# A change to a kernel

A Trainium2 kernel in raw Bass. Each change is traced through the code before it is run; then its result is given, and at the end why.

## The inputs

From the reference program:

~~~python
kernel_name = 'mk_early_fusion_d2_tok_img768_r4_2fb372'
~~~

The reference program's inputs, by name, type and shape:

~~~text
x: float32 [32, 96, 96, 3]
txt: float32 [32, 77, 192]
L0_tok_gamma: float32 [3840]
L0_tok_beta: float32 [3840]
L0_tok_W: float32 [3840, 192]
L0_tok_b: float32 [192]
L0_attn_w_qkv: float32 [576, 192]
L0_attn_w_proj: float32 [192, 192]
L0_attn_b_proj: float32 [192]
L0_ffn_v_w: float32 [192]
L0_ffn_v_b: float32 []
L0_ffn_gate_w: float32 [192, 8]
L0_ffn_gate_b: float32 [8]
L0_ffn_w1: float32 [8, 192, 768]
L0_ffn_b1: float32 [8, 768]
L0_ffn_w2: float32 [8, 768, 192]
L0_ffn_b2: float32 [8, 192]
L0_ffn_out_w: float32 [2, 192]
L0_ffn_out_b: float32 [192]
L0_ffn_bk_scale: float32 [192]
L1_attn_w_qkv: float32 [576, 192]
L1_attn_w_proj: float32 [192, 192]
L1_attn_b_proj: float32 [192]
L1_ffn_Wr: float32 [192, 8]
L1_ffn_W1: float32 [8, 192, 768]
L1_ffn_b1: float32 [8, 768]
L1_ffn_W2: float32 [8, 768, 192]
L1_ffn_b2: float32 [8, 192]
~~~

## The kernel

This version passes the check below. Parts that the changes do not touch are left out, as marked.

~~~python
from contextlib import ExitStack
import concourse.bass as bass
from concourse import mybir
F32 = mybir.dt.float32
F32R = mybir.dt.float32r
BF16 = mybir.dt.bfloat16
I32 = mybir.dt.int32
U32 = mybir.dt.uint32
ALU = mybir.AluOpType
ACT = mybir.ActivationFunctionType
AX = mybir.AxisListType
P = 128
S = 32
# ... lines 14 to 16 left out
T = NPATCH + NTXT
N = S * T
D = 192
HD = D // 2
HEADS, DH = 12, 16
G, R = 3, 4
E, F = 8, 768
FC = F // P
NF = PATCH * PATCH * SHIFTS * CH
NPIX = PATCH * PATCH * CH + 4 * PATCH * CH
KP = 120
NK = NPIX // KP
NTOK = S * NPATCH // P
TILES = 2 * N // P + E
# ... lines 31 to 34 left out
C_EYE, C_TRI, C_ONE, C_IOTA, C_REV = 0, 128, 256, 384, 512
# ... lines 36 to 49 left out
class Idx:
# ... lines 51 to 61 left out
    def turn(self):
        q = self.c // self.U
        return q if isinstance(self.m, int) and self.m == 0 else self.m + q
    def live(self, n):
        return not (isinstance(self.m, int) and self.m == 0) or 0 <= self.c < n
    def first(self, n):
        return isinstance(self.m, int) and self.m == 0 and self.c < n
# ... lines 69 to 79 left out
def fusion_kernel(nc, ins, out):
    with ExitStack() as ctx:
# ... lines 82 to 86 left out
        def sem(name):
            if name not in sems:
                sems[name] = ctx.enter_context(nc.semaphore(name))
            return sems[name]
# ... lines 91 to 94 left out
        ps = ctx.enter_context(nc.psum_tensor("ps", [P, 8, 512], F32))
        cst = sb("cst", [P, C_END])
        eye = cst[:, C_EYE:C_EYE + P]
# ... lines 98 to 106 left out
        wpr = sb("wpr", [HD, 2, D])
# ... lines 108 to 116 left out
        with ExitStack() as early:
# ... lines 118 to 122 left out
            mult = tb("mult", [P, NPIX])
# ... lines 124 to 133 left out
        UA = 4
        bst = [sb(f"bst{i}", [T, 6]) for i in range(2)]
        bs2 = [sb(f"bs2{i}", [T, 6]) for i in range(2)]
        mv1 = [sb(f"mv1{i}", [T, 4]) for i in range(2)]
        mv2 = [sb(f"mv2{i}", [T, 4]) for i in range(2)]
# ... lines 139 to 141 left out
        hb = [sb(f"hb{i}", [T, D]) for i in range(2)]
        h2 = [sb(f"h2{i}", [T, D]) for i in range(UA)]
        x2 = [sb(f"x2{i}", [T, ROW]) for i in range(UA)]
        x2T = [sb(f"x2T{i}", [HD + 1, 2, T]) for i in range(2)]
        psc = sb("psc", [T, D])
        wprb = sb("wprb", [P, G, D], BF16)
# ... lines 148 to 156 left out
        with ExitStack() as mid:
            def ab(name, shape, dt=F32):
                return mid.enter_context(nc.sbuf_tensor(name, shape, dt))
            qT = [ab(f"qT{i}", [P, G, 2, T]) for i in range(2)]
            kT = [ab(f"kT{i}", [P, G, 2, T]) for i in range(2)]
# ... lines 162 to 169 stand in the diff
        with ExitStack() as mid:
            key = ab("key", [T, S, E])
# ... lines 172 to 214 left out
            wap = ab("wap", [P, G, D])
        with ExitStack() as mid:
# ... lines 217 to 223 stand in the diff
                             "a_v a_vc a_pj a_g a_gc a_xc a_oc".split(), S)
        left |= dict.fromkeys("a_mvr a_nvr a_x2c a_qc a_s a_sub".split(), 2 * S)
        left |= dict.fromkeys([f"st_{x}{p}" for x in "hx" for p in range(UA)], 16 * (S // UA))
        left |= dict(a_yp=0, r_gap=1, r_cnt=1, r_exp=1, r_l=2 * S // CK, r_h=3 * (2 * S // CK), r_oh=2 * S // CK)
# ... lines 228 to 230 left out
        def seen(eng, name, L, count):
            eng.wait_ge(sem(name), count + left[name] if L else count)
        def at(tile, i, n, width=None):
# ... lines 234 to 237 left out
        def tok_sync(e):
            load(e, cst[:, :], ins["consts"], "consts")
            load(e, gam[:, :, :, :], ins["tok_gb"], "gam_in")
            load(e, tokb[:, :], ins["L0_tok_b"].unsqueeze(0), "gam_in")
            load(e, mult[:, :], ins["mult"], "mult_in")
# ... lines 243 to 256 left out
        def tok_pool(e):
# ... lines 258 to 261 left out
            def step(k):
                i = k + 2
                if i.live(NTOK):
                    mu = tmu[i.par]
                    e.wait_ge(sem("tk_var"), i.val + 1)
                    e.tensor_tensor(mu[:, 2:3], mu[:, 1:2], epst[:, 0:1], ALU.add).then_inc(sem("tk_rs"), 1)
# ... lines 268 to 270 left out
        def tok_vector(e):
# ... lines 272 to 274 left out
            def weights():
                e.wait_ge(sem("gam_in"), 32)
                for s in range(SHIFTS):
                    e.wait_ge(sem(f"wsh_in{s}"), 16)
                    for k in range(NK):
                        if s == 0:
                            e.tensor_scalar(weff[:, k, :], wsh[:, s, k, :], gam[:, 0, s, k:k + 1], None,
                                            ALU.mult).then_inc(sem("weff"), 1)
                        else:
                            e.wait_ge(sem("weff"), (s - 1) * NK + k + 1)
                            e.scalar_tensor_tensor(out=weff[:, k, :], in0=wsh[:, s, k, :],
                                                   scalar=gam[:, 0, s, k:k + 1], in1=weff[:, k, :],
                                                   op0=ALU.mult, op1=ALU.add).then_inc(sem("weff"), 1)
                e.wait_ge(sem("beta_w"), 1)
                e.tensor_tensor(brow[:, :], ps[0:1, 7, 0:D], tokb[:, :], ALU.add).then_inc(sem("brow"), 1)
                e.wait_ge(sem("beta_b"), 1)
                e.tensor_copy(tbias[:, :], ps[:, 7, 0:D]).then_inc(sem("tbias"), 1)
            def centre(i):
                mu = tmu[i.par]
                e.wait_ge(sem(f"pix_in{i.par}"), 16 * (i.turn + 1))
                if not i.first(UT):
                    e.wait_ge(sem("tk_T"), i.val - 2)
                e.tensor_tensor_reduce(cen[i.par][:, :], pix[i.par][:, :], mult[:, :], 1.0 / NF, 0.0,
                                       ALU.mult, ALU.add, mu[:, 0:1]).then_inc(sem("tk_mu"), 1)
# ... lines 299 to 301 left out
            def step(k):
# ... lines 303 to 316 left out
                if i.live(NTOK):
                    e.wait_ge(sem("tk_sq"), i.val + 1)
                    e.tensor_tensor_reduce(sq[:, :], sq[:, :], mult[:, :], 1.0 / NF, 0.0,
                                           ALU.mult, ALU.add, tmu[i.par][:, 1:2]).then_inc(sem("tk_var"), 1)
                i = k
                if i.live(NTOK):
# ... lines 323 to 327 left out
                    if not i.first(UT):
                        e.wait_ge(sem(f"tok_st{i.par}"), 16 * i.turn)
                    e.scalar_tensor_tensor(out=tout[i.par][:, :], in0=ps[:, 6, 0:D], scalar=tmu[i.par][:, 3:4],
                                           in1=tbias[:, :], op0=ALU.mult, op1=ALU.add).then_inc(sem("tk_out"), 1)
            steps(e, step, **TOK)
        def tok_scalar(e):
            def step(k):
# ... lines 335 to 341 left out
                if i.live(NTOK):
# ... lines 343 to 345 left out
                    e.copy(zT[i.par][:, 0:NK // 2, :],
                           ps[0:KP, 2 * i.par, :].rearrange("p (k t) -> p k t", t=P)).then_inc(sem("tk_za"), 1)
            steps(e, step, **TOK)
        def tok_tensor(e):
            e.wait_ge(sem("consts"), 16)
            def beta():
                e.wait_ge(sem("gam_in"), 32)
                for s in range(SHIFTS):
                    e.wait_ge(sem(f"wsh_in{s}"), 16)
                    for k in range(NK):
                        mm = e.matmul(ps[0:1, 7, 0:D], gam[:, 1, s, k:k + 1], wsh[:, s, k, :],
                                      start=(s == 0 and k == 0), stop=(s == SHIFTS - 1 and k == NK - 1))
                mm.then_inc(sem("beta_w"), 1)
# ... lines 359 to 361 left out
            def step(k):
                i = k + 1
                if i.live(NTOK):
# ... lines 365 to 368 left out
                    for c in range(NK):
                        mm = e.transpose(ps[0:KP, 2 * i.par + c // 4, (c % 4) * P:(c % 4 + 1) * P],
                                         cen[i.par][:, c * KP:(c + 1) * KP], eye)
                    mm.then_inc(sem("tk_T"), 1)
                i = k
                if i.live(NTOK):
# ... lines 375 to 381 left out
                    for c in range(NK):
                        mm = e.matmul(ps[:, 6, 0:D], zT[i.par][:, c, :], weff[:, c, :],
                                      start=(c == 0), stop=(c == NK - 1))
# ... lines 385 to 391 stand in the diff
                for p in range(UT):
                    e.wait_ge(sem(f"tok_st{p}"), 16 * (NTOK // UT))
# ... lines 394 to 399 left out
                load(e, wpr[:, :, :], ins["wpr0"], "w_in0")
# ... lines 401 to 420 left out
            def step(k):
                i = k
                if i.live(S):
                    seen(e, "a_h2", L, i.val + 1)
                    load(e, acc_d[L][bass.ds(i.val * T, T), :], h2[i.par][:, :], f"st_h{i.par}")
# ... lines 426 to 430 left out
        def att_pool(e, L):
            if L == 0:
# ... lines 433 to 436 left out
                for p in range(UA):
# ... lines 438 to 440 left out
                e.wait_ge(sem("x2_set"), UA)
                for p in range(UA):
# ... lines 443 to 448 left out
            def rstd(m, mv, i):
                seen(e, m, L, i.val + 1)
                e.tensor_tensor(mv[0:T, 2:3], mv[0:T, 1:2], epst[0:T, 1:2], ALU.add).then_inc(sem(m + "r"), 1)
# ... lines 452 to 457 stand in the diff
                    if not i.first(2):
                        seen(e, "a_h2", L, i.val - 1)
                    e.tensor_tensor(hb[i.par % 2][:, :], at(H, i, D), bpr[:, :], ALU.add).then_inc(sem("a_hb"), 1)
# ... lines 461 to 469 stand in the diff
        def qk_tile(L, j):
            if L == 0:
                return (qT, kT)[j.c % 2][j.c // 2 % 2]
            return (qTb, kTb)[j.c % 2][j.c // 2 % 2]
        def att_vector(e, L):
            if L == 0:
                e.wait_ge(sem("x2_set"), 2 * UA)
# ... lines 477 to 481 left out
                e.tensor_tensor(wql[:, :, :, :], wqr[:, :, :, :], wqh[:, :, :, :], ALU.subtract).then_inc(sem("wl"), 1)
                e.tensor_tensor(wvl[:, :, :], wvr[:, :, :], wvh[:, :, :], ALU.subtract).then_inc(sem("wl"), 1)
# ... lines 484 to 489 stand in the diff
                    mv = mv1[i.par % 2]
                    seen(e, "a_mvr", L, 2 * i.val + 2)
                    if not i.first(2):
                        seen(e, "a_xT", L, i.val - 1)
                    e.tensor_scalar(xn[i.par % 2][:, :], at(H, i, D), mv[:, 0:1], mv[:, 3:4],
                                    ALU.subtract, ALU.mult).then_inc(sem("a_ln"), 1)
                i = k + 6
                if i.live(S):
# ... lines 498 to 515 stand in the diff
                    mv = mv2[i.par % 2]
                    seen(e, "a_nvr", L, 2 * i.val + 2)
                    if not i.first(UA):
                        seen(e, f"st_x{i.par}", L, 16 * i.turn)
                        seen(e, "a_x2T", L, i.val - 3)
                    e.tensor_scalar(x2[i.par][:, 0:D], h2[i.par][:, :], mv[:, 0:1], mv[:, 3:4],
                                    ALU.subtract, ALU.mult).then_inc(sem("a_x2"), 1)
# ... lines 523 to 532 left out
                    else:
                        e.tensor_scalar(vb[i.par % 2][:, :, 0:DH], src, 0.0, 0.5,
                                        ALU.is_ge, ALU.subtract).then_inc(sem("a_vc"), 1)
# ... lines 536 to 541 stand in the diff
                    if not j.first(UA):
                        seen(e, "a_s", L, 2 * (j.val - 2))
# ... lines 544 to 549 stand in the diff
                    seen(e, "a_aT", L, i.val + 1)
                    e.reciprocal(rs[:, :], av[:, :, DH]).then_inc(sem("a_rc"), 1)
                    seen(e, "a_rc", L, i.val + 1)
                    if not i.first(1):
                        seen(e, "a_oT", L, i.val)
                    e.tensor_tensor(on[:, :, :], av[:, :, 0:DH], rs[:, :].unsqueeze(2).broadcast_to([T, HEADS, DH]),
                                    ALU.mult).then_inc(sem("a_on"), 1)
# ... lines 557 to 563 stand in the diff
                    seen(e, "a_xc", L, i.val + 1)
# ... lines 565 to 592 stand in the diff
                e.wait_ge(sem("w_in0"), 80)
                e.copy(wqh[:, :, :, :], wqr[:, :, :, :]).then_inc(sem("wh"), 1)
                e.copy(wvh[:, :, :], wvr[:, :, :]).then_inc(sem("wh"), 1)
            else:
                prepare_scalar(e)
            def step(k):
                def exp(h):
# ... lines 600 to 606 stand in the diff
                    seen(e, "a_av", L, i.val + 1)
                    if L == 0:
                        if not i.first(1):
                            seen(e, "a_aT", L, i.val)
                        e.copy(avT[:, :], ps[:, 6, 0:G * T]).then_inc(sem("a_ac"), 1)
                    else:
                        if not i.first(1):
                            seen(e, "a_pj", L, i.val)
                        e.copy(oTb[:, :, :], ps[:, 6, 0:G * T].rearrange("p (g t) -> p g t", g=G)
                               ).then_inc(sem("a_oc"), 1)
                exp(1)
# ... lines 618 to 624 stand in the diff
                    seen(e, "a_qm", L, j.val + 1)
                    if not j.first(UA):
                        seen(e, "a_s", L, 2 * (j.val - 2))
                    scale = 1.0 if j.c % 2 else DH ** -0.5
                    for b, gs in ((4, slice(0, 2)), (5, slice(2, 3))):
                        e.mul(qk_tile(L, j)[:, gs, :, :], part_view(b), scale).then_inc(sem("a_qc"), 1)
                i = k + -1
                if i.live(S):
# ... lines 633 to 636 left out
                    e.copy(x2T[i.par % 2][0:HD, 0, :], src[0:HD, 0, :]).then_inc(sem("a_x2c"), 1)
                    e.copy(x2T[i.par % 2][:, 1, :], src[0:HD + 1, 1, :]).then_inc(sem("a_x2c"), 1)
                i = k + 5
                if i.live(S):
                    seen(e, "a_xT", L, i.val + 1)
                    if not i.first(UA):
                        seen(e, "a_v", L, i.val - 2)
                    e.copy(xTh[i.c // 2 % 2][0:HD, :, i.c % 2, :], ps[0:HD, 4, 0:2 * T].rearrange("p (c t) -> p c t", c=2)
                           ).then_inc(sem("a_xc"), 1)
                i = k
                if i.live(S) and L == 0:
                    seen(e, "a_oT", L, i.val + 1)
                    if not i.first(1):
                        seen(e, "a_pj", L, i.val)
                    e.copy(oT[:, :, :], ps[0:HD, 6, 0:2 * T].rearrange("p (c t) -> p c t", c=2)).then_inc(sem("a_oc"), 1)
            steps(e, step, **ATT)
        def att_tensor(e, L):
# ... lines 654 to 660 left out
            dh = 32 if L == 0 else DH
            passes = ((0, 0), (0, 1), (1, 0)) if L == 0 else ((0, 0), (0, 1))
            wq_, wv_, x_ = (wqh, wql), (wvh, wvl), (xTh, xTl)
            def turn(k, h):
# ... lines 665 to 689 stand in the diff
                if i.live(S):
                    seen(e, "a_vc", L, i.val + 1)
                    if not i.first(1):
                        seen(e, "a_oc", L, i.val)
                    if L == 0:
                        seen(e, "a_pa", L, i.val + 1)
                        seen(e, "a_pd", L, i.val + 1)
                    else:
                        seen(e, "a_sub", L, 2 * i.val + 2)
# ... lines 699 to 705 stand in the diff
                i = k + 2
                if i.live(S):
# ... lines 708 to 713 left out
                    for c in range(2):
                        for a, b in passes:
                            n_ -= 1
                            mm = e.matmul(ps[0:T, 7, 0:D], x_[b][i.c // 2 % 2][:, c, i.c % 2, :], wv_[a][:, c, :],
# ... lines 718 to 723 stand in the diff
                    for g in range(G):
                        mm = e.transpose(ps[0:T, 6, g * P:(g + 1) * P], avT[:, g * T:(g + 1) * T], eye)
                    mm.then_inc(sem("a_aT"), 1)
                j = k + 3
# ... lines 728 to 737 stand in the diff
                        n_ = 0
                        for c in range(2):
                            for a, b in passes:
                                mm = e.matmul(ps[:, 4 + g // 2, g % 2 * 2 * T:(g % 2 + 1) * 2 * T],
# ... lines 742 to 745 left out
                    mm.then_inc(sem("a_qm"), 1)
                turn(k, 1)
                i = k + -1
                if i.live(S):
# ... lines 750 to 752 left out
                    e.transpose(ps[0:HD, 7, 0:T], x2[i.par][:, 0:HD], eye[0:T, 0:T])
                    e.transpose(ps[0:HD + 1, 7, T:2 * T], x2[i.par][:, HD:D + 1],
                                eye[0:T, 0:T]).then_inc(sem("a_x2T"), 1)
                i = k + 5
                if i.live(S):
                    seen(e, "a_ln", L, i.val + 1)
                    if (k + 3).live(S):
                        seen(e, "a_qc", L, 2 * (k.val + 4))
                    elif not i.first(1):
                        seen(e, "a_xl", L, i.val)
                    e.transpose(ps[0:HD, 4, 0:T], xn[i.par % 2][:, 0:HD], eye[0:T, 0:T])
                    e.transpose(ps[0:HD, 4, T:2 * T], xn[i.par % 2][:, HD:D], eye[0:T, 0:T]).then_inc(sem("a_xT"), 1)
                i = k
                if i.live(S) and L == 0:
                    seen(e, "a_on", L, i.val + 1)
                    o = on[:, :, :].rearrange("n h d -> n (h d)")
                    e.transpose(ps[0:HD, 6, 0:T], o[:, 0:HD], eye[0:T, 0:T])
                    e.transpose(ps[0:HD, 6, T:2 * T], o[:, HD:D], eye[0:T, 0:T]).then_inc(sem("a_oT"), 1)
                i = k + -1
                if i.live(S):
                    seen(e, "a_x2c", L, 2 * i.val + 2)
                    for c in range(2):
                        kk = HD + c
# ... lines 776 to 794 stand in the diff
            e.activation(waq[:, :, :], wqr[0:HD, :, :, :].rearrange("p c j o -> p c (j o)"), ACT.Abs).then_inc(sem("wabs"), 1)
            e.activation(wav[:, :, :], wvr[0:HD, :, :], ACT.Abs).then_inc(sem("wabs"), 1)
            e.activation(wap[:, :, :], wraw[:, :, :], ACT.Abs).then_inc(sem("wabs"), 1)
        def prepare_tensor(e):
# ... lines 799 to 806 left out
            for g in range(G):
                mm = e.matmul(ps[0:T, 3, 0:D], cst[:, C_ONE:C_ONE + T], wap[:, g, :], start=(g == 0), stop=(g == G - 1))
            mm.then_inc(sem("abs_sum"), 1)
# ... lines 810 to 814 left out
            for i in range(S):
                if i % 2 == 0 and i >= 4:
                    e.wait_ge(sem("sp_add"), i // 2 - 1)
                mm = e.matmul(ps[0:T, 4 + i // 2 % 2, (i % 2) * D:(i % 2 + 1) * D], fT[:, i * T:(i + 1) * T],
                              spg[:, :], start=True, stop=True)
                if i % 2:
                    mm.then_inc(sem("sp_mm"), 1)
        def prepare_vector(e):
# ... lines 823 to 833 left out
            chained(e.tensor_tensor(f[0], fw[:, :, 0], bw[:, ::-1, 0], ALU.add))
            chained(e.tensor_tensor(f[0], f[0], av[:, :, 0], ALU.subtract))
            chained(e.tensor_tensor(f[0], f[0], alt, ALU.mult))
            chained(e.tensor_tensor(f[1], fw[:, :, 1], bw[:, ::-1, 1], ALU.add))
            chained(e.tensor_tensor(f[1], f[1], av[:, :, 1], ALU.subtract))
            chained(e.tensor_tensor(f[2], f[0], f[0], ALU.mult))
            chained(e.tensor_tensor(f[3], f[1], f[1], ALU.mult))
            chained(e.tensor_tensor(f[2], f[2], f[3], ALU.add))
            chained(e.reciprocal(f[4], f[2]))
            chained(e.tensor_tensor(f[5], f[0], f[4], ALU.mult))
            chained(e.scalar_tensor_tensor(out=f[6], in0=f[1], scalar=-1.0, in1=f[4], op0=ALU.mult, op1=ALU.mult))
# ... lines 845 to 850 left out
            for c in range(2):
                two = lambda w: w[:, c, :, :].rearrange("p (b j) o -> p b (j o)", b=2)
                e.scalar_tensor_tensor(out=two(wqh), in0=ps[:, 0:2, 0:G * P], scalar=0.0, in1=two(wqr),
                                       op0=ALU.is_gt, op1=ALU.mult).then_inc(sem("signs"), 1)
                e.scalar_tensor_tensor(out=wvh[:, c, :], in0=ps[:, 2, 0:D], scalar=0.0, in1=wvr[:, c, :],
                                       op0=ALU.is_gt, op1=ALU.mult).then_inc(sem("signs"), 1)
            e.tensor_scalar(wprb[:, :, :], wraw[:, :, :], 0.0, 0.5, ALU.is_ge, ALU.subtract).then_inc(sem("signs"), 1)
            e.tensor_scalar(psc[:, :], ps[0:T, 3, 0:D], 4.0 / D, None, ALU.mult).then_inc(sem("psc"), 1)
            e.wait_ge(sem("sp_in"), 32)
            e.tensor_tensor(spg[:, :], spw[:, :], bks[:, :], ALU.mult).then_inc(sem("spg"), 1)
            e.wait_ge(sem("h_in1"), 16)
            for j in range(S // 2):
                hj = H[:, 2 * j * D:2 * (j + 1) * D]
                e.wait_ge(sem("sp_mm"), j + 1)
                e.tensor_tensor(hj, hj, ps[0:T, 4 + j % 2, 0:2 * D], ALU.add).then_inc(sem("sp_add"), 1)
            e.wait_ge(sem("sp_add"), S // 2)
            e.wait_ge(sem("psc"), 1)
            e.wait_ge(sem("vb_set"), 2)
        KB = 2 * S
        def route_vector(e, L):
# ... lines 871 to 875 left out
            def bc(x, axis, shape):
                return x.unsqueeze(axis).broadcast_to(shape)
# ... lines 878 to 884 left out
            for c in range(2):
                chained(e.tensor_reduce(top[c][:, :], lg2[:, :, :], AX.X, ALU.max))
                chained(e.tensor_tensor(key[:, :, :], lg2[:, :, :], bc(top[c][:, :], 2, TSE), ALU.is_equal))
                chained(e.tensor_tensor(key[:, :, :], key[:, :, :], keys, ALU.mult))
                chained(e.tensor_reduce(kmx[c][:, :], key[:, :, :], AX.X, ALU.max))
                chained(e.tensor_tensor(sel[c][:, :, :], keys, bc(kmx[c][:, :], 2, TSE), ALU.is_equal))
                if c == 0:
                    chained(e.scalar_tensor_tensor(out=lg2[:, :, :], in0=sel[0][:, :, :], scalar=-3e38,
                                                   in1=lg2[:, :, :], op0=ALU.mult, op1=ALU.add))
            chained(e.tensor_tensor(msk[:, :, :].rearrange("t e s -> t s e"), sel[0][:, :, :], sel[1][:, :, :], ALU.add))
# ... lines 895 to 899 left out
            chained(e.tensor_tensor_scan(inc2, cst[0:T, C_RST:C_RST + E * S], total, 0.0, ALU.mult, ALU.add))
            chained(e.tensor_tensor(ceil[:, :, :], bc(incl[:, :, S - 1], 2, [T, E, NCEIL]),
                                    bc(cst[0:T, C_CEIL:C_CEIL + NCEIL], 1, [T, E, NCEIL]), ALU.is_gt))
            chained(e.tensor_reduce(cnt[:, 0, :], ceil[:, :, :], AX.X, ALU.add))
            chained(e.tensor_tensor_scan(cnt[:, 1, :], cst[0:T, C_ONE:C_ONE + E], cnt[:, 0, :], 0.0, ALU.mult, ALU.add))
            chained(e.tensor_tensor(cnt[:, 2, :], cnt[:, 1, :], cnt[:, 0, :], ALU.subtract))
            chained(e.tensor_scalar(cnt[:, 3, :], cnt[:, 2, :], float(P), None, ALU.mult))
            pos2 = pos[:, :, :].rearrange("t e s -> t (e s)")
            chained(e.tensor_tensor(pos2, inc2, total, ALU.subtract))
            chained(e.tensor_tensor(pos2, pos2, within, ALU.add))
            chained(e.tensor_tensor(pos[:, :, :], pos[:, :, :], bc(cnt[:, 3, :], 2, TES), ALU.add))
            for c in range(2):
                chained(e.tensor_tensor(key[:, :, :], sel[c][:, :, :], pos[:, :, :].rearrange("t e s -> t s e"), ALU.mult))
                chained(e.tensor_reduce(slot[:, c, :], key[:, :, :], AX.X, ALU.add))
# ... lines 914 to 919 left out
            chained(e.tensor_reduce(etf[:, :], et[:, :, :], AX.X, ALU.add))
            chained(e.tensor_scalar(eti[:, :], etf[:, :], float(E - 1), None, ALU.min))
            seen(e, "r_exp", L, 1)
            chained(e.tensor_scalar(wts[:, 2, :], wts[:, 1, :], 1.0, None, ALU.add))
            chained(e.reciprocal(wts[:, 2, :], wts[:, 2, :]))
            chained(e.tensor_tensor(wts[:, 3, :], wts[:, 1, :], wts[:, 2, :], ALU.mult))
            chained(e.tensor_tensor(comb[:, :, :], sel[0][:, :, :], bc(wts[:, 2, :], 2, TSE), ALU.mult))
            chained(e.tensor_tensor(cmb2[:, :, :], sel[1][:, :, :], bc(wts[:, 3, :], 2, TSE), ALU.mult))
            chained(e.tensor_tensor(comb[:, :, :], comb[:, :, :], cmb2[:, :, :], ALU.add))
            for c in range(KB // CK):
                p = c % 2
                ksl = slice(c * CK, (c + 1) * CK)
# ... lines 932 to 940 left out
                e.tensor_scalar(oht[p][:, :, 0, :], ohh[:, :, :], cst[0:T, C_P1:C_P1 + 1], None,
                                ALU.mult).then_inc(sem("r_h"), 1)
                b0 = C_IOB + (c * CK) % S
                e.tensor_tensor(oht[p][:, :, 1, :], ohh[:, :, :], bc(cst[0:T, b0:b0 + CK], 2, [T, CK, TILES]),
                                ALU.mult).then_inc(sem("r_h"), 1)
# ... lines 946 to 948 left out
            chained(e.scalar_tensor_tensor(out=tid[:, :], in0=tks[:, 1, :], scalar=float(T), in1=tks[:, 0, :],
                                           op0=ALU.mult, op1=ALU.add))
            chained(e.tensor_tensor(gidx[:, :], tid[:, :], used[:, :], ALU.subtract))
            chained(e.tensor_scalar(used[:, :], used[:, :], -UNUSED - 1.0, float(UNUSED), ALU.mult, ALU.add))
            chained(e.tensor_tensor(sidx[:, :], tid[:, :], used[:, :], ALU.add))
            return seq[0]
        def route_tensor(e, L):
# ... lines 956 to 964 left out
            for c in range(KB // CK):
                seen(e, "r_l", L, c + 1)
                seen(e, "r_h", L, 3 * c + 3)
                for q in range(CK):
                    j = c * CK + q
                    mm = e.matmul(ps[:, 5, 0:2 * TILES], ohl[c % 2][:, q, :],
                                  oht[c % 2][:, q, :, :].rearrange("t a j -> t (a j)"),
                                  start=(j == 0), stop=(j == KB - 1))
                mm.then_inc(sem("r_oh"), 1)
        def route_scalar(e, L):
            seen(e, "r_gap", L, 1)
            e.activation(wts[:, 1, :], wts[:, 0, :], ACT.Exp).then_inc(sem("r_exp"), 1)
# ... lines 977 to 982 left out
        def exp_pool(e, L):
# ... lines 984 to 1002 left out
            def step(k):
# ... lines 1004 to 1010 left out
                e.indirect_dma_start(out=acc_d[L], out_offset=bass.IndirectOffsetOnAxis(ap=scur[i.par][:, :], axis=0),
                                     in_=yw[i.par][:, :], in_offset=None, bounds_check=bound, oob_is_err=False,
                                     compute_op=ALU.add).then_inc(sem("m_sc"), 16)
# ... lines 1014 to 1025 left out
        def exp_tensor(e, L):
            e.wait_ge(sem(f"r_dve{L}"), ROUTE_ALL[L])
            e.wait_ge(sem(f"we_in{L}"), 48)
            def step(k):
                i = k
                if i.live(TILES):
                    seen(e, "m_act", L, 2 * i.val + 2)
                    for c in range(FC):
                        mm = e.transpose(ps[:, 2 + c // 3, (c % 3) * P:(c % 3 + 1) * P], hact[:, c * P:(c + 1) * P], eye)
                    mm.then_inc(sem("m_hT"), 1)
                i = k + 2
                if i.live(TILES):
# ... lines 1038 to 1041 left out
                    e.transpose(ps[0:HD + 1, 5, P:2 * P], xg[i.par][:, HD:D + 1], eye).then_inc(sem("m_xT"), 1)
                i = k + 1
                if i.live(TILES):
                    ex = expert_of(e, i)
                    seen(e, "m_xc", L, 2 * i.val + 2)
                    for b in range(2):
                        for c in range(2):
                            kk = HD + c
                            w = w1[0:kk, c, bass.ds(ex * F + b * (F // 2), F // 2)]
                            mm = e.matmul(ps[:, b, 0:F // 2], xgT[i.par][0:kk, c, :], w, start=(c == 0), stop=(c == 1))
                        mm.then_inc(sem("m_up"), 1)
                i = k
                if i.live(TILES):
# ... lines 1055 to 1060 left out
                    for c in range(FC):
                        mm = e.matmul(ps[:, 4, 0:D], hTs[:, c, :], w2f[:, bass.ds(ex * (FC * D) + c * D, D)],
                                      start=(c == 0), stop=(c == FC - 1))
                    mm.then_inc(sem("m_dn"), 1)
            steps(e, step, **EXP)
        def exp_scalar(e, L):
            func = ACT.Gelu_apprx_tanh if L == 0 else ACT.Relu
            def step(k):
                i = k
                if i.live(TILES):
# ... lines 1071 to 1073 left out
                    e.copy(hTs[:, 0:3, :], ps[:, 2, 0:3 * P].rearrange("p (c t) -> p c t", c=3)).then_inc(sem("m_hc"), 1)
                i = k + 2
                if i.live(TILES):
# ... lines 1077 to 1080 left out
                    e.copy(xgT[i.par][0:HD, 0, :], src[0:HD, 0, :]).then_inc(sem("m_xc"), 1)
                    e.copy(xgT[i.par][:, 1, :], src[0:HD + 1, 1, :]).then_inc(sem("m_xc"), 1)
# ... lines 1083 to 1091 left out
        def exp_vector(e, L):
# ... lines 1093 to 1103 left out
            def chain(k, u):
# ... lines 1105 to 1113 left out
                e.scalar_tensor_tensor(out=b[:, :], in0=a[:, :], scalar=nrm[:, 1:2], in1=avec[:, bass.ds(2 * t, 2)],
                                       op0=ALU.mult, op1=ALU.add).then_inc(sem("chain"), 1)
                e.wait_ge(sem("chain"), done + 3)
                e.tensor_copy(xy[:, bass.ds(2 * t, 2)], b[:, :]).then_inc(sem("chain"), 1)
            def step(k, with_chain):
# ... lines 1119 to 1128 left out
                e.tensor_tensor(yb[:, :], ps[:, 4, 0:D], b2[:, bass.ds(ex * D, D)], ALU.add).then_inc(sem("m_y"), 1)
# ... lines 1130 to 1132 left out
                e.tensor_scalar(yw[i.par][:, :], yb[:, :], xg[i.par][:, bass.ds(ex + (D + 1), 1)], None,
                                ALU.mult).then_inc(sem("m_yw"), 1)
# ... lines 1135 to 1202 left out
def _layout(a):
# ... lines 1204 to 1223 left out
    one = np.ones((q * q * SHIFTS * CH, 1), np.int64)
    m = spread(one)[..., 0]
    out["mult"] = np.tile((m > 0).sum(0).astype(np.float32)[None], (P, 1))
# ... lines 1227 to 1229 left out
    for L in range(2):
# ... lines 1231 to 1281 left out
~~~

## The check

Each version is built for the chip and then run in the instruction-level simulator with its race detector on. The run must end, and the outputs must be finite and agree with the reference within bounds. A version can fail by a data race, a semaphore race, a deadlock, NaN or inf, wrong values, a read of memory that it has not written, or a refusal by the build. The simulator fills memory that was never written with NaN and refuses most reads of bytes that still belong to an earlier tile. The race detector takes semaphore waits and drains, with what follows from them, as order. Queue order serves between TensorE's matmuls and transposes, except in the row-tile case below; on another engine it does not order a compute instruction's write after an earlier compute instruction's read, whatever the distance. It also counts as data races, when nothing orders them, two engines on one PSUM bank and 32-partition quadrant, reads included; two matmuls from different row tiles of one tiling mode into one bank and quadrant; and two Pool instructions in which different Q7 cores both read or both write the same 16 partitions, the cores being counted from each operand's start partition. A wait on an engine's compute instruction covers its earlier compute instructions. Most reads of SBUF or PSUM bytes last written under another tensor's name are refused, padding included.

## Change 1, to the kernel above

~~~diff
--- before.py
+++ after.py
@@ -162,8 +162,8 @@
             vv = [ab(f"vv{i}", [T, HEADS, 2 * DH]) for i in range(2)]
             avT = ab("avT", [P, G * T])
             mx = ab("mx", [T, HEADS])
-            pr = ab("pr", [T, R, G, T])
-            pT = ab("pT", [T, R, G, T])
+            pr = ab("pr", [T, G, R, T])
+            pT = ab("pT", [T, G, R, T])
             rs = ab("rs", [T, HEADS])
             on = ab("on", [T, HEADS, DH])
             oT = ab("oT", [HD, 2, T])
@@ -217,7 +217,7 @@
             qTb = [ab(f"qTb{i}", [P, G, 2, T], BF16) for i in range(2)]
             kTb = [ab(f"kTb{i}", [P, G, 2, T], BF16) for i in range(2)]
             vb = [ab(f"vb{i}", [T, HEADS, 2 * DH], BF16) for i in range(2)]
-            binq = [ab(f"binq{i}", [T, R, G, T], BF16) for i in range(2)]
+            binq = [ab(f"binq{i}", [T, G, R, T], BF16) for i in range(2)]
             oTb = ab("oTb", [P, G, T], BF16)
             ypr = ab("ypr", [T, D])
         left = dict.fromkeys("a_h2 a_x2 a_ln a_hb a_bs a_mv a_cs a_nv a_x2T a_xT a_av a_xl a_qm "
@@ -385,7 +385,7 @@
                     mm.then_inc(sem("tk_mm"), 1)
             steps(e, step, **TOK)
         ATT = dict(first=-6, last=S, whole=(4, S - 7), U=UA)
-        HALVES = (slice(0, R // 2), slice(R // 2, R))
+        PARTS = (slice(0, 2), slice(2, G))
         def att_sync(e, L):
             if L == 0:
                 e.wait_ge(sem("tk_out"), NTOK)
@@ -452,6 +452,9 @@
                 seen(e, m + "r", L, 2 * i.val + 1)
                 e.tensor_tensor(mv[0:T, 3:4], mv[0:T, 2:3], nhalf[0:T], ALU.pow).then_inc(sem(m + "r"), 1)
             def step(k):
+                i = k + 6
+                if i.live(S):
+                    rstd("a_mv", mv1[i.par % 2], i)
                 i = k + 1
                 if i.live(S):
                     seen(e, "a_ln", L, i.val + 1)
@@ -461,9 +464,6 @@
                 i = k
                 if i.live(S):
                     rstd("a_nv", mv2[i.par % 2], i)
-                i = k + 6
-                if i.live(S):
-                    rstd("a_mv", mv1[i.par % 2], i)
             steps(e, step, **ATT)
         def part_view(b):
             return (ps[:, 4, 0:4 * T] if b == 4 else ps[:, 5, 0:2 * T]).rearrange("p (g i t) -> p g i t", i=2, t=T)
@@ -484,6 +484,22 @@
             else:
                 prepare_vector(e)
             e.wait_ge(sem(f"h_in{L}"), 32 if L == 0 else 16)
+            def residual(k):
+                i = k
+                if i.live(S):
+                    seen(e, "a_pj", L, i.val + 1)
+                    seen(e, "a_hb", L, i.val + 1)
+                    if not i.first(UA):
+                        seen(e, f"st_h{i.par}", L, 16 * i.turn)
+                    y = ps[0:T, 3, 0:D]
+                    if L == 1:
+                        e.tensor_tensor(ypr[:, :], y, psc[:, :], ALU.mult).then_inc(sem("a_yp"), 1)
+                        seen(e, "a_yp", L, i.val + 1)
+                        y = ypr[:, :]
+                    e.tensor_tensor(h2[i.par][:, :], y, hb[i.par % 2][:, :], ALU.add).then_inc(sem("a_h2"), 1)
+                    seen(e, "a_h2", L, i.val + 1)
+                    e.bn_stats(bs2[i.par % 2][:, :], h2[i.par][:, :]).then_inc(sem("a_cs"), 1)
+                    seen(e, "a_cs", L, i.val + 1)
             def step(k):
                 i = k + 5
                 if i.live(S):
@@ -498,18 +514,18 @@
                     e.bn_stats(bst[i.par % 2][:, :], at(H, i, D)).then_inc(sem("a_bs"), 1)
                 i = k + 1
                 if i.live(S) and L == 0:
-                    for h, rr in enumerate(HALVES):
-                        sc = ps[0:T, rr, 0:G * T].rearrange("n r (g m) -> n r g m", g=G)
-                        mx3 = mx[:, :].rearrange("n (r g) -> n r g", r=R)[:, rr, :]
+                    for h, gs in enumerate(PARTS):
+                        sc = ps[0:T, gs, 0:R * T].rearrange("n g (r m) -> n g r m", r=R)
+                        mx3 = mx[:, :].rearrange("n (g r) -> n g r", g=G)[:, gs, :]
                         seen(e, "a_s", L, 2 * i.val + h + 1)
                         e.tensor_reduce(mx3, sc, AX.X, ALU.max).then_inc(sem("a_mx"), 1)
                         seen(e, "a_mx", L, 2 * i.val + h + 1)
-                        e.tensor_tensor(pr[:, rr, :, :], sc, mx3.unsqueeze(3).broadcast_to([T, 2, G, T]),
+                        e.tensor_tensor(pr[:, gs, :, :], sc, mx3.unsqueeze(3).broadcast_to([T, gs.stop - gs.start, R, T]),
                                         ALU.subtract).then_inc(sem("a_sub"), 1)
                 if i.live(S) and L == 1:
-                    for h, rr in enumerate(HALVES):
+                    for h, gs in enumerate(PARTS):
                         seen(e, "a_s", L, 2 * i.val + h + 1)
-                        e.tensor_scalar(binq[i.par % 2][:, rr, :, :], ps[0:T, rr, 0:G * T].rearrange("n r (g m) -> n r g m", g=G),
+                        e.tensor_scalar(binq[i.par % 2][:, gs, :, :], ps[0:T, gs, 0:R * T].rearrange("n g (r m) -> n g r m", r=R),
                                         0.0, None, ALU.is_gt).then_inc(sem("a_sub"), 1)
                 i = k + -1
                 if i.live(S):
@@ -536,6 +552,8 @@
                 i = k + 6
                 if i.live(S):
                     e.bn_aggr(mv1[i.par % 2][:, 0:2], bst[i.par % 2][:, :]).then_inc(sem("a_mv"), 1)
+                if L == 1:
+                    residual(k)
                 j = k + 3
                 if j.live(S) and L == 1:
                     seen(e, "a_qm", L, j.val + 1)
@@ -544,6 +562,8 @@
                     for b, gs in ((4, slice(0, 2)), (5, slice(2, 3))):
                         e.tensor_scalar(qk_tile(L, j)[:, gs, :, :], part_view(b), 0.0, 0.5,
                                         ALU.is_ge, ALU.subtract).then_inc(sem("a_qc"), 1)
+                if L == 1 and k.live(S):
+                    e.bn_aggr(mv2[k.par % 2][:, 0:2], bs2[k.par % 2][:, :]).then_inc(sem("a_nv"), 1)
                 i = k
                 if i.live(S) and L == 0:
                     av = ps[0:T, 6, 0:G * P].rearrange("n (h d) -> n h d", h=HEADS)
@@ -557,7 +577,7 @@
                 i = k + 1
                 if i.live(S) and L == 0:
                     seen(e, "a_pt", L, 2 * i.val + 2)
-                    e.tensor_copy(pT[:, 2:4, :, :], ps[0:T, 2:4, 0:G * T].rearrange("m r (g n) -> m r g n", g=G)
+                    e.tensor_copy(pT[:, 2, :, :], ps[0:T, 2, 0:R * T].rearrange("m (r n) -> m r n", r=R)
                                   ).then_inc(sem("a_pd"), 1)
                 i = k + 5
                 if i.live(S):
@@ -565,28 +585,14 @@
                     pb = i.c // 2 % 2
                     e.tensor_tensor(xTl[pb][0:HD, :, i.c % 2, :], ps[0:HD, 4, 0:2 * T].rearrange("p (c t) -> p c t", c=2),
                                     xTh[pb][0:HD, :, i.c % 2, :], ALU.subtract).then_inc(sem("a_xl"), 1)
-                i = k
-                if i.live(S):
-                    seen(e, "a_pj", L, i.val + 1)
-                    seen(e, "a_hb", L, i.val + 1)
-                    if not i.first(UA):
-                        seen(e, f"st_h{i.par}", L, 16 * i.turn)
-                    y = ps[0:T, 5, 0:D]
-                    if L == 1:
-                        e.tensor_tensor(ypr[:, :], y, psc[:, :], ALU.mult).then_inc(sem("a_yp"), 1)
-                        seen(e, "a_yp", L, i.val + 1)
-                        y = ypr[:, :]
-                    e.tensor_tensor(h2[i.par][:, :], y, hb[i.par % 2][:, :], ALU.add).then_inc(sem("a_h2"), 1)
-                    seen(e, "a_h2", L, i.val + 1)
-                    e.bn_stats(bs2[i.par % 2][:, :], h2[i.par][:, :]).then_inc(sem("a_cs"), 1)
-                    seen(e, "a_cs", L, i.val + 1)
+                if L == 0:
+                    residual(k)
                 i = k + -1
                 if i.live(S):
                     seen(e, "a_g", L, i.val + 1)
                     e.tensor_copy(at(lgt, i, E + 1), ps[0:T, 7, 0:E + 1]).then_inc(sem("a_gc"), 1)
-                i = k
-                if i.live(S):
-                    e.bn_aggr(mv2[i.par % 2][:, 0:2], bs2[i.par % 2][:, :]).then_inc(sem("a_nv"), 1)
+                if L == 0 and k.live(S):
+                    e.bn_aggr(mv2[k.par % 2][:, 0:2], bs2[k.par % 2][:, :]).then_inc(sem("a_nv"), 1)
             steps(e, step, **ATT)
         def att_scalar(e, L):
             if L == 0:
@@ -600,7 +606,7 @@
                     i = k + 1
                     if i.live(S) and L == 0:
                         seen(e, "a_sub", L, 2 * i.val + h + 1)
-                        e.activation(pr[:, HALVES[h], :, :], pr[:, HALVES[h], :, :], ACT.Exp).then_inc(sem("a_e"), 1)
+                        e.activation(pr[:, PARTS[h], :, :], pr[:, PARTS[h], :, :], ACT.Exp).then_inc(sem("a_e"), 1)
                 exp(0)
                 i = k
                 if i.live(S):
@@ -618,7 +624,7 @@
                 i = k + 1
                 if i.live(S) and L == 0:
                     seen(e, "a_pt", L, 2 * i.val + 1)
-                    e.copy(pT[:, 0:2, :, :], ps[0:T, 0:2, 0:G * T].rearrange("m r (g n) -> m r g n", g=G)
+                    e.copy(pT[:, 0:2, :, :], ps[0:T, 0:2, 0:R * T].rearrange("m g (r n) -> m g r n", r=R)
                            ).then_inc(sem("a_pa"), 1)
                 j = k + 3
                 if j.live(S) and L == 0:
@@ -665,25 +671,39 @@
                 i = k + 1
                 if i.live(S) and L == 0:
                     seen(e, "a_e", L, 2 * i.val + h + 1)
-                    for r in range(HALVES[h].start, HALVES[h].stop):
+                    for g in range(PARTS[h].start, PARTS[h].stop):
+                        for r in range(R):
+                            mm = e.transpose(ps[0:T, g, r * T:(r + 1) * T], pr[:, g, r, :], eye[0:T, 0:T])
+                    mm.then_inc(sem("a_pt"), 1)
+            def project(k):
+                i = k
+                if i.live(S):
+                    seen(e, "a_oc", L, i.val + 1)
+                    if not i.first(1):
+                        seen(e, "a_h2" if L == 0 else "a_yp", L, i.val)
+                    if L == 0:
+                        for c in range(2):
+                            mm = e.matmul(ps[0:T, 3, 0:D], oT[:, c, :], wpr[:, c, :], start=(c == 0), stop=(c == 1))
+                    else:
                         for g in range(G):
-                            mm = e.transpose(ps[0:T, r, g * T:(g + 1) * T], pr[:, r, g, :], eye[0:T, 0:T])
-                    mm.then_inc(sem("a_pt"), 1)
+                            mm = e.matmul(ps[0:T, 3, 0:D], oTb[:, g, :], wprb[:, g, :],
+                                          start=(g == 0), stop=(g == G - 1))
+                    mm.then_inc(sem("a_pj"), 1)
             def step(k):
                 i = k + 1
                 if i.live(S):
                     seen(e, "a_qc", L, 2 * (i.val + 2 - i.c % 2))
                     pb, u = i.c // 2 % 2, i.c % 2
                     q_, k_ = (qT[pb], kT[pb]) if L == 0 else (kTb[pb], qTb[pb])
-                    for h, rr in enumerate(HALVES):
+                    for h, gs in enumerate(PARTS):
                         if not i.first(1):
                             if L == 0:
                                 seen(e, ("a_pa", "a_pd")[h], L, i.val)
                             else:
                                 seen(e, "a_sub", L, 2 * i.val + h - 1)
-                        for g in range(G):
-                            for r in range(rr.start, rr.stop):
-                                mm = e.matmul(ps[0:T, r, g * T:(g + 1) * T], q_[32 * r:32 * r + dh, g, u, :],
+                        for g in range(gs.start, gs.stop):
+                            for r in range(R):
+                                mm = e.matmul(ps[0:T, g, r * T:(r + 1) * T], q_[32 * r:32 * r + dh, g, u, :],
                                               k_[32 * r:32 * r + dh, g, u, :], start=True, stop=True)
                         mm.then_inc(sem("a_s"), 1)
                 i = k
@@ -699,7 +719,7 @@
                     for g in range(G):
                         for r in range(R):
                             v_ = vv[i.par % 2] if L == 0 else vb[i.par % 2]
-                            w_ = pT[:, r, g, :] if L == 0 else binq[i.par % 2][:, r, g, :]
+                            w_ = pT[:, g, r, :] if L == 0 else binq[i.par % 2][:, g, r, :]
                             mm = e.matmul(ps[32 * r:32 * r + 32, 6, g * T:(g + 1) * T], v_[:, R * g + r, :], w_,
                                           start=True, stop=True)
                     mm.then_inc(sem("a_av"), 1)
@@ -718,6 +738,8 @@
                                           start=(n_ == 2 * len(passes) - 1), stop=(n_ == 0))
                     mm.then_inc(sem("a_v"), 1)
                 turn(k, 0)
+                if L == 1:
+                    project(k)
                 i = k
                 if i.live(S) and L == 0:
                     seen(e, "a_ac", L, i.val + 1)
@@ -728,10 +750,6 @@
                 if j.live(S):
                     p = j.c // 2 * 2 - j.c
                     seen(e, "a_xl", L, j.val + p + 2)
-                    if (k + -1).live(S):
-                        seen(e, "a_h2", L, k.val)
-                        if L == 1:
-                            seen(e, "a_yp", L, k.val)
                     if (k + 4).live(S):
                         seen(e, "a_xl", L, k.val + 5)
                     for g in range(G):
@@ -776,19 +794,8 @@
                         mm = e.matmul(ps[0:T, 7, 0:E + 1], x2T[i.par % 2][0:kk, c, :], wg[0:kk, c, :],
                                       start=(c == 0), stop=(c == 1))
                     mm.then_inc(sem("a_g"), 1)
-                i = k
-                if i.live(S):
-                    seen(e, "a_oc", L, i.val + 1)
-                    if (k + 3).live(S):
-                        seen(e, "a_qc", L, 2 * (k.val + 4))
-                    if L == 0:
-                        for c in range(2):
-                            mm = e.matmul(ps[0:T, 5, 0:D], oT[:, c, :], wpr[:, c, :], start=(c == 0), stop=(c == 1))
-                    else:
-                        for g in range(G):
-                            mm = e.matmul(ps[0:T, 5, 0:D], oTb[:, g, :], wprb[:, g, :],
-                                          start=(g == 0), stop=(g == G - 1))
-                    mm.then_inc(sem("a_pj"), 1)
+                if L == 0:
+                    project(k)
             steps(e, step, **ATT)
         def prepare_scalar(e):
             e.wait_ge(sem("w_in1"), 80)
~~~

### Trace

1. The diff, hunk by hunk.
 - `pr`, `pT`: `[T, R, G, T]` becomes `[T, G, R, T]`, the same bytes.
 - `binq`: the same swap.
 - `HALVES` over r (0:2, 2:4) becomes `PARTS` over g (0:2, 2:3).
 - att_pool: `rstd("a_mv", ...)` for k+6 moves from last to first in the step.
 - att_vector: `residual(k)` is defined and reads y from bank 3, formerly bank 5. At L == 1 it is called after the `a_mv` bn_aggr; at L == 0 it stays at its old place. The `mv2` bn_aggr moves for L == 1.
 - Softmax, binarise and the pT copies: views `ps[0:T, gs, 0:R * T]`, banks 0,1 and then 2; exp takes `pr[:, PARTS[h], :, :]`.
 - att_tensor: `turn` transposes into bank g at columns r*T. `project` writes bank 3. Score matmuls go to bank g, columns r*T. The AV moving operand is indexed [g, r]. The `a_h2`/`a_yp` waits ahead of the qk matmuls go, as does the `a_qc` wait ahead of the projection. `project(k)` runs after `turn(k, 0)` at L == 1.

2. Shapes. G = 3, R = 4, HEADS = 12. `mx` viewed as "(g r)" with g=G gives [T, 3, 4]; part 0 takes [T, 2, 4] and part 1 takes [T, 1, 4]. The broadcast uses `gs.stop - gs.start`, 2 and then 1, so it matches `sc`. A bank holds 512 fp32. The existing view `ps[:, 4, 0:4 * T]` is already 4T wide, the same as R*T, so no new width appears. `pT[:, 2, :, :]` is [T, R, T] against `ps[0:T, 2, 0:R * T]` split as (r n), which matches.

3. Does the head numbering stay consistent? Score (g, r) uses `q_[32 * r:..., g, u, :]`, the transpose puts `pr[:, g, r, :]` in bank g at slot r, the copies keep [g, r], and AV takes `pT[:, g, r, :]` with `v_[:, R * g + r, :]`. The softmax is per head. Consistent, and `binq[:, g, r, :]` agrees too.

4. Score matmuls, first live trip at L == 0 (i.c = 0). The lines are `for g in range(gs.start, gs.stop): for r in range(R): mm = e.matmul(ps[0:T, g, r * T:(r + 1) * T], q_[32 * r:32 * r + dh, g, u, :], ...)`, with dh = 32.
 - g=0, r=0: operands on SBUF partitions 0:32, row tile 0, output bank 0, partitions 0:T, columns 0:T.
 - g=0, r=1: operands on partitions 32:64, row tile 32, output bank 0, the same partitions, columns T:2T.
 - g=0, r=2 and r=3: row tiles 64 and 96, bank 0 again.
 All four start their output at partition 0, so they share quadrant 0 of bank 0. K and M are equal in all four, so the tiling mode is one. The former loop wrote `ps[0:T, r, ...]`, which gave each row tile its own bank.

5. Does anything order r=0 before r=1? Between them stands no wait and no instruction. The only increment, `mm.then_inc(sem("a_s"), 1)`, comes after the whole part. Disjoint columns do not separate them: the Trainium skill's PSUM page says that different row tiles must not access one bank at the same time, and that two TensorE writes from different row tiles of one tiling mode into one bank and quadrant raise PSUM_COLLISION or give wrong sums. Queue order is no help across row tiles, since such matmuls run concurrently in the array. The check names this pair as a data race.

6. Does it recur? Part 1 (g=2) puts four row tiles in bank 2. A middle trip such as i = 16 does the same, and so does i = 31. At L == 1, dh = 16 with starts 0, 32, 64, 96 again gives four row groups into one bank. The conflict is in every trip.

7. The transposes in `turn` contract over T partitions starting at 0 for every r (`pr[:, g, r, :]`, `eye[0:T, 0:T]`), so they all use the same row position. AV writes `ps[32 * r:32 * r + 32, 6, ...]` with K = T: different column tiles, one row position. No row-tile conflict in either.

8. Bank reuse of 0 to 2 at L == 0. Scores part 0 wait `a_pa` >= i.val, and the ScalarE copy reads banks 0:2. Part 1 waits `a_pd`, and the VectorE copy reads bank 2. Transposes wait `a_e`, which follows the subtract that read the scores. At L == 1 the wait is `a_sub` 2*i.val + h - 1: for i = 1, 1 and then 2, which are trip 0's two reads. Closed.

9. Bank 3. `project(k)` waits `a_h2` (L == 0) or `a_yp` (L == 1) at i.val, which is the previous trip's read of y. The qk matmuls write banks 4 and 5 only, and bank 5 no longer holds the projection, so the removed `a_h2`/`a_yp` waits protected a reader that has moved. The setup read of bank 3 through `psc` precedes VectorE's `a_vc`, on which AV, `a_oc` and so the L == 1 projection depend. Closed.

10. Is there a cycle at L == 1? Tensor step k: scores(k+1), AV(k), V(k+2), project(k), then qk(k+3). Project needs `a_oc`(k) from ScalarE, which needs only AV(k) and the earlier `a_pj`. VectorE's residual(k) needs `a_pj`(k), before it reaches `a_qc`(k+3). It also needs `a_hb`(k), from Pool step k-1. Pool step k starts on `a_mv`(k+6), which VectorE issues ahead of residual(k), and `a_nv`(k) comes later in VectorE's step with Pool's `rstd("a_nv", ...)` also last. No loop is seen in the printed lines. At L == 0 the projection keeps its end-of-step place.

11. Weighing. Numbers, shapes, bank reuse and the printed waits hold. The fault is step 4's: four row tiles write one bank and quadrant with nothing between them, on every schedule and from the first live score trip of layer 0. PSUM_COLLISION on the chip would be its consequence, but the race detector should meet it first. The forecast is a data race on PSUM bank 0 between the r=0 and r=1 score matmuls.

Verdict before the run: it fails with a data race (chance of passing: 4 in 100).

### Result

The version failed with a data race.

~~~text
PsumBankConflict: PSUM bank conflict (core 0): PE WRITE(ps) and the earlier PE WRITE(ps) both use PSUM bank 0, partitions 0-31, and nothing orders them: the earlier instruction is PE instruction #236 and engine PE is only synchronized with PE instructions through #233. PSUM collision: two Tensor Engine matmuls from different row tiles (stationary operands at SBUF partitions 0 and 32, tiling mode 32x128) write the same PSUM bank quadrant (partitions 0-112 and 0-112) without ordering. The PE array runs different row tiles of one tiling mode concurrently; on trn2 this is NRT error 1004 (PSUM_COLLISION) at 4 or more fp32 columns per matmul and silently wrong sums at 1-2 columns.
Prior Instruction I-4620 :  PE Matmult wait:S[a_qc]>=4 out=[dt.float32@ps_set:[[4096, 113], [1, 113]]] in=[dt.float32@kT0_set:[[678, 32], [1, 113]], dt.float32@qT0_set:[[678, 32], [1, 113]]] start_tensor_calc=True stop_tensor_calc=True tile_size=(32, 128) tile_position=(0, 0) 
Current Instruction I-4621 :  PE Matmult out=[dt.float32@ps_set+113:[[4096, 113], [1, 113]]] in=[dt.float32@kT0_set+21696:[[678, 32], [1, 113]], dt.float32@qT0_set+21696:[[678, 32], [1, 113]]] start_tensor_calc=True stop_tensor_calc=True tile_size=(32, 128) tile_position=(32, 0) 
  Fil
~~~

## Trying a fix

Steps 4 and 5 found this fault: the message's I-4620 and I-4621 are the g=0 score matmuls at `ps` columns 0 and 113, row tiles 0 and 32, bank 0, tiling mode 32x128. Each row tile must complete before the next writes that bank.

~~~diff
--- before.py
+++ after.py
@@ -226,4 +226,5 @@
         left |= dict.fromkeys([f"st_{x}{p}" for x in "hx" for p in range(UA)], 16 * (S // UA))
         left |= dict(a_yp=0, r_gap=1, r_cnt=1, r_exp=1, r_l=2 * S // CK, r_h=3 * (2 * S // CK), r_oh=2 * S // CK)
+        left |= dict(a_row=2 * (R - 1) * S)
         left |= dict.fromkeys("m_gi m_si m_yw m_xT m_hT m_hc m_hd m_y m_dn".split(), TILES)
         left |= dict.fromkeys("m_act m_xc m_up".split(), 2 * TILES) | {"m_sc": 16 * TILES}
@@ -702,8 +703,12 @@
                             else:
                                 seen(e, "a_sub", L, 2 * i.val + h - 1)
-                        for g in range(gs.start, gs.stop):
-                            for r in range(R):
+                        for r in range(R):
+                            if r:
+                                seen(e, "a_row", L, 2 * (R - 1) * i.val + (R - 1) * h + r)
+                            for g in range(gs.start, gs.stop):
                                 mm = e.matmul(ps[0:T, g, r * T:(r + 1) * T], q_[32 * r:32 * r + dh, g, u, :],
                                               k_[32 * r:32 * r + dh, g, u, :], start=True, stop=True)
+                            if r < R - 1:
+                                mm.then_inc(sem("a_row"), 1)
                         mm.then_inc(sem("a_s"), 1)
                 i = k
~~~

Every change of row tile now waits for the last matmul of the previous one, and the existing `a_pa`, `a_pd` and `a_sub` waits order successive trips. Each part adds three increments, so a trip adds six and layer 0 leaves 6 * S. `a_s` keeps its count. The three-bank scores and early projection remain. The risks are one more semaphore, its expressions in the loop, and a fault in the moved waits hidden so far; a pass is likely. Chance of passing: 84 in 100.

The patched version passed the check.

The run confirms that no order was missing beyond the row-tile waits; it was not made on a chip. The patch cures the fault and gives up the overlap of row tiles within a part. It keeps the three score banks and bank 3 projection. "Every change of row tile now waits" is too wide: from r=3 of part 0 to r=0 of part 1 no `a_row` wait stands, and none is needed, since the bank differs.

## Why change 1 failed

The rule that decides the case stands in the message and on the Trainium skill's PSUM page: different row tiles of one tiling mode may not write one bank and quadrant unordered, and queue order does not separate them.

Before the change, `ps[0:T, r, g * T:(g + 1) * T]` gave each row tile its own bank, so the score matmuls that shared one were all of one row tile. A chip would be harmed: at this width both sources give error 1004.

The trace in hindsight. The forecast was right, by the real cause. Step 4 decided it, and step 5 showed that nothing stands between the two matmuls.

Step 10 says `a_oc`(k) "needs only AV(k) and the earlier `a_pj`". Its own waits are those, but ScalarE's queue also holds the previous step's x2T and `xTh` copies ahead of it, the latter waiting `a_xT` and `a_v`. Its no-cycle reading also rests partly on left-out lines, such as the waits of the V matmuls.

The failing run stopped at the first score trip and left steps 8, 9 and 10 open. The patched version ran both layers to the end with the bank 3 projection in place and showed no race and no deadlock, which bears out their conclusions. No step asked what the removed `a_qc` wait had protected; the patched version passed without it.

To carry over. When a PSUM layout is regrouped, list for each matmul the SBUF start partition of its stationary operand and its output bank and quadrant; where two different row tiles of one tiling mode share a bank and quadrant, they need a wait or an explicit drain between them, even at disjoint columns.
